# A change to a kernel

A Trainium2 kernel in Tile. Each change is traced through the code before it is run; then its result is given, and at the end why.

## The inputs

The reference program's inputs, by name, type and shape:

~~~text
x: float32 [2, 1024, 256]
cond_2048: float32 [2, 512]
cond_1024: float32 [2, 256]
mask_BxS_ik0: int32 [2, 1024]
mask_BxS_ff1: float32 [2, 1024]
L0_cond_ln_g: float32 [256]
L0_cond_ln_b: float32 [256]
L0_cond_ada_w: float32 [768, 512]
L0_cond_ada_b: float32 [768]
L0_cond_in_proj_w: float32 [1024, 256]
L0_cond_conv_w: float32 [512, 4]
L0_cond_conv_b: float32 [512]
L0_cond_x_proj_w: float32 [96, 512]
L0_cond_dt_proj_w: float32 [512, 64]
L0_cond_dt_proj_b: float32 [512]
L0_cond_A_log: float32 [512, 16]
L0_cond_D_param: float32 [512]
L0_cond_out_proj_w: float32 [256, 512]
L1_cond_norm1_g: float32 [256]
L1_cond_norm1_b: float32 [256]
L1_cond_norm2_g: float32 [256]
L1_cond_norm2_b: float32 [256]
L1_cond_Wx: float32 [512, 256]
L1_cond_bx: float32 [512]
L1_cond_Wz: float32 [512, 256]
L1_cond_bz: float32 [512]
L1_cond_Wf: float32 [256, 512]
L1_cond_bf: float32 [256]
L1_cond_Wada: float32 [768, 512]
L1_cond_bada: float32 [768]
L1_cond_Wc1: float32 [512, 512]
L1_cond_bc1: float32 [512]
L1_cond_Wc2: float32 [512, 512]
L1_cond_bc2: float32 [512]
L1_cond_Wdbc1: float32 [96, 512]
L1_cond_Wdt1: float32 [512, 64]
L1_cond_bdt1: float32 [512]
L1_cond_Alog1: float32 [512, 16]
L1_cond_Dp1: float32 [512]
L1_cond_Wdbc2: float32 [96, 512]
L1_cond_Wdt2: float32 [512, 64]
L1_cond_bdt2: float32 [512]
L1_cond_Alog2: float32 [512, 16]
L1_cond_Dp2: float32 [512]
L2_cond_norm_scale: float32 [256]
L2_cond_norm_bias: float32 [256]
L2_cond_Wq: float32 [256, 256]
L2_cond_bq: float32 [256]
L2_cond_Wk: float32 [256, 256]
L2_cond_bk: float32 [256]
L2_cond_Wv: float32 [256, 256]
L2_cond_bv: float32 [256]
L2_cond_film_emb_W: float32 [512, 512]
L2_cond_film_emb_b: float32 [512]
L2_cond_film_norm_scale: float32 [256]
L2_cond_film_norm_bias: float32 [256]
L2_cond_film_out_W: float32 [256, 256]
L2_cond_film_out_b: float32 [256]
L3_cond_norm_w: float32 [256]
L3_cond_norm_b: float32 [256]
L3_cond_q_w: float32 [256, 256]
L3_cond_q_b: float32 [256]
L3_cond_k_w: float32 [256, 256]
L3_cond_k_b: float32 [256]
L3_cond_v_w: float32 [256, 256]
L3_cond_v_b: float32 [256]
L3_cond_emb_w: float32 [512, 512]
L3_cond_emb_b: float32 [512]
L3_cond_sb_norm_w: float32 [256]
L3_cond_sb_norm_b: float32 [256]
L3_cond_out_w: float32 [256, 256]
L3_cond_out_b: float32 [256]
~~~

## The kernel

This version passes the check below.

~~~python
from contextlib import ExitStack
import concourse.bass as bass
import concourse.tile as tile
from concourse import mybir
from concourse._compat import with_exitstack
from concourse.bass import ts
from concourse.bass_utils import run_bass_kernel_spmd
from concourse.masks import make_identity
F32 = mybir.dt.float32
I32 = mybir.dt.int32
AF = mybir.ActivationFunctionType
ALU = mybir.AluOpType
AX = mybir.AxisListType
B, T, D, DI, N, R = 2, 1024, 256, 512, 16, 64
H, DH = 16, 16
P = 128
NT = T // P
EPS = 1e-5
NEG = -1e30
_COLS = {}
_NCOLS = 0
for _name, _n in (
    ("ln_g0", 2), ("ln_b0", 2), ("ada_b0", 4), ("conv_w", 16), ("conv_b", 4),
    ("dt_b0", 4), ("D0", 4), ("Alog0", 64),
    ("n2g", 2), ("n2b", 2), ("bx", 4), ("bz", 4), ("bc1", 4), ("bc2", 4),
    ("dt_b1", 4), ("dt_b2", 4), ("D1", 4), ("D2", 4), ("Alog1", 64), ("Alog2", 64),
    ("ng2", 2), ("nb2", 2), ("bk2", 2), ("emb_b2", 4), ("fg2", 2), ("fb2", 2),
    ("ng3", 2), ("nb3", 2), ("bq3", 4), ("bk3", 4), ("emb_b3", 4), ("fg3", 2), ("fb3", 2),
    ("mask3", 16),
):
    _COLS[_name] = (_NCOLS, _n)
    _NCOLS += _n
_ROWS = {n: i for i, n in enumerate(("bf1", "bq2", "bv2", "bo2", "bv3", "bo3"))}
@with_exitstack
def kernel_body(ctx: ExitStack, tc: tile.TileContext, a: dict, out: bass.AP):
    nc = tc.nc
    const = ctx.enter_context(tc.tile_pool(name="const", bufs=1))
    wp = ctx.enter_context(tc.tile_pool(name="wp", bufs=1))
    xp = ctx.enter_context(tc.tile_pool(name="xp", bufs=1))
    act = ctx.enter_context(tc.tile_pool(name="act", bufs=19))
    bcp = ctx.enter_context(tc.tile_pool(name="bcp", bufs=2))
    hbp = ctx.enter_context(tc.tile_pool(name="hbp", bufs=4))
    small = ctx.enter_context(tc.tile_pool(name="small", bufs=2))
    dram = ctx.enter_context(tc.tile_pool(name="dram", bufs=2, space=bass.MemoryType.DRAM))
    psA = ctx.enter_context(tc.tile_pool(name="psA", bufs=2, space=bass.MemoryType.PSUM))
    psB = ctx.enter_context(tc.tile_pool(name="psB", bufs=1, space=bass.MemoryType.PSUM))
    psC = ctx.enter_context(tc.tile_pool(name="psC", bufs=2, space=bass.MemoryType.PSUM))
    def abuf(shape=(P, T), dtype=F32):
        return act.tile(list(shape), dtype, tag="act", name="act_t")
    def wide():
        return psA.tile([P, T], F32, tag="wide", name="wide_t")
    def solo():
        return psB.tile([P, T], F32, tag="solo", name="solo_t")
    def bank():
        return psC.tile([P, 512], F32, tag="bank", name="bank_t")
    def hb():
        return hbp.tile([P, T], F32, tag="hb", name="hb_t")
    cols = const.tile([P, _NCOLS], F32, tag="cols", name="cols")
    nc.sync.dma_start(cols, a["cols"])
    cT = const.tile([P, 4, B], F32, tag="cT", name="cT")
    nc.sync.dma_start(cT, a["condT"])
    x = [
        [xp.tile([P, 4, D], F32, tag=f"x{b}{i}", name=f"x{b}{i}") for i in range(2)]
        for b in range(B)
    ]
    for b in range(B):
        for i in range(2):
            nc.sync.dma_start(
                x[b][i], a["x"][b, ts(i, 512), :].rearrange("(t p) d -> p t d", p=P)
            )
    rows = const.tile([1, len(_ROWS) * D], F32, tag="rows", name="rows")
    nc.scalar.dma_start(rows, a["rows"])
    mcol_i = const.tile([P, B * NT], I32, tag="mcol_i", name="mcol_i")
    nc.scalar.dma_start(mcol_i, a["mask_i_cols"])
    ident = const.tile([P, P], F32, tag="ident", name="ident")
    make_identity(nc, ident)
    ones = const.tile([1, P], F32, tag="ones", name="ones")
    nc.gpsimd.memset(ones, 1.0)
    eps = const.tile([P, 1], F32, tag="eps", name="eps")
    nc.gpsimd.memset(eps, EPS)
    one = const.tile([P, 1], F32, tag="one", name="one")
    nc.gpsimd.memset(one, 1.0)
    blk = const.tile([P, P], F32, tag="blk", name="blk")
    nc.gpsimd.memset(blk, 1.0)
    blk3 = blk.rearrange("p (j i) -> p j i", i=DH)
    nc.gpsimd.affine_select(
        out=blk3, in_=blk3, compare_op=ALU.is_ge, fill=0.0, base=0,
        pattern=[[-DH, 8], [0, DH]], channel_multiplier=1,
    )
    nc.gpsimd.affine_select(
        out=blk3, in_=blk3, compare_op=ALU.is_ge, fill=0.0, base=DH - 1,
        pattern=[[DH, 8], [0, DH]], channel_multiplier=-1,
    )
    sel = const.tile([1, P], F32, tag="sel", name="sel")
    nc.gpsimd.memset(sel, 0.0)
    nc.gpsimd.memset(sel.rearrange("p (j i) -> p j i", i=32)[:, :, 17:18], 1.0)
    keep = const.tile([P, B * NT], F32, tag="keep", name="keep")
    nc.vector.tensor_scalar(keep, mcol_i, 1.0, None, ALU.not_equal)
    def col(name, i=0, n=1):
        at, size = _COLS[name]
        assert i + n <= size
        return cols[:, at + i : at + i + n]
    def row(name):
        return rows[:, ts(_ROWS[name], D)]
    negA = []
    for i in range(3):
        t = const.tile([P, 64], F32, tag=f"negA{i}", name=f"negA{i}")
        nc.scalar.activation(t, col(f"Alog{i}", 0, 64), AF.Exp)
        nc.vector.tensor_scalar_mul(t, t, -1.0)
        negA.append(t)
    sc = const.tile([P, 4, B], F32, tag="sc", name="sc")
    nc.scalar.activation(sc, cT, AF.Silu)
    scb = abuf((P, 4, B, P))
    nc.vector.tensor_copy(scb, sc.unsqueeze(3).to_broadcast([P, 4, B, P]))
    def load_k(name, width):
        tiles = []
        for k in range(4):
            t = abuf((P, width))
            nc.scalar.dma_start(t, a[name][ts(k, P), :])
            tiles.append(t)
        return tiles
    def cond_cols(w, bias, n):
        o = const.tile([P, n, B], F32, tag=f"cc_{bias}", name=f"cc_{bias}")
        ps = bank()
        for c in range(n):
            for k in range(4):
                nc.tensor.matmul(
                    ps[:, c * B : (c + 1) * B], w[k][:, ts(c, P)], sc[:, k, :],
                    start=(k == 0), stop=(k == 3),
                )
        nc.vector.tensor_tensor(
            o, ps[:, : n * B].rearrange("p (c b) -> p c b", b=B),
            col(bias, 0, n).unsqueeze(2).to_broadcast([P, n, B]), ALU.add,
        )
        return o
    def cond_rows(w, brow, at, b, name):
        o = const.tile([P, D], F32, tag=name, name=name)
        ps = bank()
        for k in range(4):
            nc.tensor.matmul(
                ps[:, :D], scb[:, k, b, :], w[k][:, at : at + D], start=(k == 0), stop=False
            )
        nc.tensor.matmul(ps[:, :D], ones, brow[:, at : at + D], start=False, stop=True)
        nc.scalar.copy(o, ps[:, :D])
        return o
    def affine(mod, scale_at, shift_at, g, bias, name):
        s = const.tile([P, 2, B], F32, tag=f"{name}s", name=f"{name}s")
        o = const.tile([P, 2, B], F32, tag=f"{name}o", name=f"{name}o")
        for c in range(2):
            nc.vector.tensor_scalar(
                s[:, c, :], mod[:, scale_at + c, :], 1.0, None, ALU.add
            )
            nc.vector.scalar_tensor_tensor(
                o[:, c, :], s[:, c, :], col(bias, c), mod[:, shift_at + c, :], ALU.mult, ALU.add
            )
            nc.vector.tensor_scalar(s[:, c, :], s[:, c, :], col(g, c), None, ALU.mult)
        return s, o
    brow0 = abuf((1, 3 * D))
    nc.scalar.dma_start(brow0, a["ada_row0"])
    w = load_k("ada_w0", 3 * D)
    s0, o0 = affine(cond_cols(w, "ada_b0", 4), 2, 0, "ln_g0", "ln_b0", "aff0")
    gate0 = [cond_rows(w, brow0, 2 * D, b, f"gate0_{b}") for b in range(B)]
    def weight(name, tag, k, width):
        t = wp.tile([P, k, width], F32, tag=tag, name=f"w_{name}")
        nc.sync.dma_start(t, a[name].rearrange("(k p) m -> p k m", p=P))
        return t
    def weight64(name, tag):
        t = wp.tile([R, DI], F32, tag=tag, name=f"w_{name}")
        nc.sync.dma_start(t, a[name])
        return t
    w_in = weight("in_w", "wA", 2, 2 * DI)
    w_xp0 = weight("xp_w0", "xp0", 4, R + 2 * N)
    w_dt0 = weight64("dt_w0", "dt0")
    w_out0 = weight("out_w0", "wB", 4, D)
    w_xz = weight("xz_w", "wC", 2, 2 * DI)
    w_c1 = weight("c1_w", "c1", 4, DI)
    w_c2 = weight("c2_w", "c2", 4, DI)
    w_xp1 = weight("xp_w1", "xp1", 4, R + 2 * N)
    w_dt1 = weight64("dt_w1", "dt1")
    w_xp2 = weight("xp_w2", "xp2", 4, R + 2 * N)
    w_dt2 = weight64("dt_w2", "dt2")
    w_f = weight("f_w", "wf", 4, D)
    brow1 = abuf((1, 3 * D))
    nc.scalar.dma_start(brow1, a["ada_row1"])
    w = load_k("ada_w1", 3 * D)
    g1 = abuf((P, 2, D))
    nc.scalar.dma_start(g1[:, 0, :], a["norm1_g"].partition_broadcast(P))
    nc.scalar.dma_start(g1[:, 1, :], a["norm1_b"].partition_broadcast(P))
    s1, o1, gate1 = [], [], []
    for b in range(B):
        o = cond_rows(w, brow1, 0, b, f"shift1_{b}")
        s = cond_rows(w, brow1, D, b, f"scale1_{b}")
        gate1.append(cond_rows(w, brow1, 2 * D, b, f"gate1_{b}"))
        t = small.tile([P, D], F32, tag="t", name="t")
        nc.vector.tensor_scalar(s, s, 1.0, None, ALU.add)
        nc.vector.tensor_tensor(t, s, g1[:, 1, :], ALU.mult)
        nc.vector.tensor_tensor(o, o, t, ALU.add)
        nc.vector.tensor_tensor(s, s, g1[:, 0, :], ALU.mult)
        s1.append(s)
        o1.append(o)
    w = load_k("emb_w2", 2 * D)
    s2, o2 = affine(cond_cols(w, "emb_b2", 4), 0, 2, "fg2", "fb2", "aff2")
    w = load_k("emb_w3", 2 * D)
    s3, o3 = affine(cond_cols(w, "emb_b3", 4), 0, 2, "fg3", "fb3", "aff3")
    def normed(src):
        mv = small.tile([P, NT, 2], F32, tag="mv", name="mv")
        for t in range(NT):
            st = small.tile([P, 6], F32, tag="st", name="st", bufs=4)
            nc.vector.bn_stats(st, src[t // 4][:, t % 4, :])
            nc.vector.bn_aggr(mv[:, t, :], st)
        rstd = small.tile([P, NT], F32, tag="rstd", name="rstd")
        nc.scalar.activation(rstd, mv[:, :, 1], AF.Sqrt, bias=eps)
        nc.vector.reciprocal(rstd, rstd)
        res = []
        for i in range(2):
            o = abuf((P, 4, D))
            for j in range(4):
                t = 4 * i + j
                nc.vector.tensor_scalar(
                    o[:, j, :], src[i][:, j, :], mv[:, t, 0:1], rstd[:, t : t + 1],
                    ALU.subtract, ALU.mult,
                )
            res.append(o)
        return res
    def channels(src, func, scale, bias):
        res = [abuf() for _ in range(2)]
        for i in range(2):
            for c in range(2):
                ps = bank()
                for j in range(4):
                    nc.tensor.transpose(ps[:, ts(j, P)], src[i][:, j, ts(c, P)], ident)
                nc.scalar.activation(
                    res[c][:, ts(i, 512)], ps, func, bias=bias(c), scale=scale(c)
                )
        return res
    def project(w, wat, src, m, ch):
        ps = bank()
        n = len(src)
        for k in range(n):
            nc.tensor.matmul(
                ps, w[:, k, wat + m * P : wat + (m + 1) * P], src[k][:, ts(ch, 512)],
                start=(k == 0), stop=(k == n - 1),
            )
        return ps
    def by_position(w, src, t2, bias=None):
        ps = bank().rearrange("p (t d) -> p t d", t=2)
        n = len(src)
        for i in range(2):
            for k in range(n):
                nc.tensor.matmul(
                    ps[:, i, :], src[k][:, ts(2 * t2 + i, P)], w[:, k, :],
                    start=(k == 0), stop=(bias is None and k == n - 1),
                )
            if bias is not None:
                nc.tensor.matmul(ps[:, i, :], ones, row(bias), start=False, stop=True)
        return ps
    def twice(v):
        return v.unsqueeze(1).to_broadcast([P, 2, D])
    def ssm(u, w_xp, w_dt, dt_b, nA, Dp, rev, finish):
        dbl = abuf((R + 2 * N, T))
        for ch in range(2):
            ps = bank()
            for k in range(4):
                nc.tensor.matmul(
                    ps[: R + 2 * N, :], w_xp[:, k, :], u[k][:, ts(ch, 512)],
                    start=(k == 0), stop=(k == 3),
                )
            nc.scalar.copy(dbl[:, ts(ch, 512)], ps[: R + 2 * N, :])
        bc_d = dram.tile([2 * N, T], F32, tag="bc_d", name="bc_d")
        nc.sync.dma_start(bc_d, dbl[R : R + 2 * N, :])
        bc_n = bc_d.rearrange("(k n) t -> k n t", k=2)
        dt = [None] * 4
        dtu = [None] * 4
        for d in range(4):
            dt[d], dtu[d] = abuf(), abuf()
            for ch in range(2):
                ps = bank()
                nc.tensor.matmul(
                    ps, w_dt[:, ts(d, P)], dbl[:R, ts(ch, 512)], start=True, stop=True
                )
                nc.scalar.activation(dt[d][:, ts(ch, 512)], ps, AF.Abs, bias=col(dt_b, d))
                nc.vector.tensor_scalar(
                    dtu[d][:, ts(ch, 512)], ps, col(dt_b, d), 0.0, ALU.add, ALU.max
                )
            nc.scalar.activation(dt[d], dt[d], AF.Exp, scale=-1.0)
        for d in range(4):
            nc.scalar.activation(dt[d], dt[d], AF.Ln, bias=one)
            nc.vector.tensor_tensor(dt[d], dt[d], dtu[d], ALU.add)
            nc.vector.tensor_tensor(dtu[d], dt[d], u[d], ALU.mult)
        for pair in range(2):
            ys = [wide() for _ in range(2)]
            for n in range(N):
                bc = bcp.tile([P, 2, T], F32, tag="bc", name="bc")
                nc.sync.dma_start(bc, bc_n[:, n, :].partition_broadcast(P))
                for j in range(2):
                    d = 2 * pair + j
                    dA = solo()
                    nc.scalar.activation(
                        dA, dt[d], AF.Exp, scale=nA[:, d * N + n : d * N + n + 1]
                    )
                    dBu = hb()
                    nc.gpsimd.tensor_tensor(dBu, dtu[d], bc[:, 0, :], ALU.mult)
                    h = hb()
                    if rev:
                        nc.vector.tensor_tensor_scan(
                            h[:, ::-1], dA[:, ::-1], dBu[:, ::-1], 0.0, ALU.mult, ALU.add
                        )
                    else:
                        nc.vector.tensor_tensor_scan(h, dA, dBu, 0.0, ALU.mult, ALU.add)
                    nc.vector.tensor_tensor(h, h, bc[:, 1, :], ALU.mult)
                    for ch in range(2):
                        nc.tensor.matmul(
                            ys[j][:, ts(ch, 512)], ident, h[:, ts(ch, 512)],
                            start=(n == 0), stop=(n == N - 1),
                        )
            for j in range(2):
                d = 2 * pair + j
                nc.vector.scalar_tensor_tensor(
                    u[d], u[d], col(Dp, d), ys[j], ALU.mult, ALU.add
                )
                finish(d, u[d])
    def layer0(b):
        xn = channels(
            normed(x[b]), AF.Identity,
            lambda c: s0[:, c, b : b + 1], lambda c: o0[:, c, b : b + 1],
        )
        u = []
        for m in range(4):
            xin = abuf()
            for ch in range(2):
                nc.scalar.copy(xin[:, ts(ch, 512)], project(w_in, 0, xn, m, ch))
            t = abuf()
            nc.vector.tensor_scalar(t, xin, col("conv_w", 4 * m + 3), None, ALU.mult)
            for j in range(1, 4):
                nc.vector.scalar_tensor_tensor(
                    t[:, j:], xin[:, : T - j], col("conv_w", 4 * m + 3 - j), t[:, j:],
                    ALU.mult, ALU.add,
                )
            nc.scalar.activation(t, t, AF.Silu, bias=col("conv_b", m))
            u.append(t)
        sz = []
        for m in range(4):
            t = abuf()
            for ch in range(2):
                nc.scalar.activation(
                    t[:, ts(ch, 512)], project(w_in, DI, xn, m, ch), AF.Silu
                )
            sz.append(t)
        def finish(d, y):
            nc.gpsimd.tensor_tensor(y, y, sz[d], ALU.mult)
        ssm(u, w_xp0, w_dt0, "dt_b0", negA[0], "D0", False, finish)
        for t2 in range(NT // 2):
            ps = by_position(w_out0, u, t2)
            t = small.tile([P, 2, D], F32, tag="t2", name="t2")
            nc.vector.tensor_tensor(t, ps, twice(gate0[b]), ALU.mult)
            xs = x[b][t2 // 2][:, ts(t2 % 2, 2), :]
            nc.gpsimd.tensor_tensor(xs, xs, t, ALU.add)
    def layer1(b):
        skip = normed(x[b])
        for i in range(2):
            for j in range(2):
                v = skip[i][:, ts(j, 2), :]
                nc.vector.tensor_tensor(v, v, twice(s1[b]), ALU.mult)
                nc.gpsimd.tensor_tensor(v, v, twice(o1[b]), ALU.add)
        xn = channels(
            normed(skip), AF.Identity, lambda c: col("n2g", c), lambda c: col("n2b", c)
        )
        mz, am, z1, z2 = [], [], [], []
        for m in range(4):
            t = abuf()
            for ch in range(2):
                nc.scalar.activation(
                    t[:, ts(ch, 512)], project(w_xz, DI, xn, m, ch), AF.Identity,
                    bias=col("bz", m),
                )
            mz.append(t)
        for m in range(4):
            t = abuf()
            for ch in range(2):
                nc.scalar.activation(
                    t[:, ts(ch, 512)], project(w_xz, 0, xn, m, ch), AF.Silu, bias=col("bx", m)
                )
            am.append(t)
        for z, wz, bz in ((z1, w_c1, "bc1"), (z2, w_c2, "bc2")):
            for m in range(4):
                t = abuf()
                for ch in range(2):
                    nc.scalar.activation(
                        t[:, ts(ch, 512)], project(wz, 0, mz, m, ch), AF.Identity,
                        bias=col(bz, m),
                    )
                z.append(t)
        ssm(z1, w_xp1, w_dt1, "dt_b1", negA[1], "D1", False, lambda d, y: None)
        def finish(d, y):
            nc.gpsimd.tensor_tensor(y, y, z1[d], ALU.add)
            nc.gpsimd.tensor_tensor(y, y, am[d], ALU.mult)
        ssm(z2, w_xp2, w_dt2, "dt_b2", negA[2], "D2", True, finish)
        for t2 in range(NT // 2):
            ps = by_position(w_f, z2, t2, "bf1")
            v = skip[t2 // 2][:, ts(t2 % 2, 2), :]
            t = small.tile([P, 2, D], F32, tag="t2", name="t2")
            nc.vector.tensor_tensor(t, ps, v, ALU.add)
            nc.vector.tensor_tensor(t, t, twice(gate1[b]), ALU.mult)
            xs = x[b][t2 // 2][:, ts(t2 % 2, 2), :]
            nc.gpsimd.tensor_tensor(xs, xs, t, ALU.add)
    def stylize(b, y, s, o, w_o, bias, last):
        hT = channels(
            normed(y), AF.Silu, lambda c: s[:, c, b : b + 1], lambda c: o[:, c, b : b + 1]
        )
        for t2 in range(NT // 2):
            ps = by_position(w_o, hT, t2, bias)
            xs = x[b][t2 // 2][:, ts(t2 % 2, 2), :]
            nc.vector.tensor_tensor(xs, xs, ps, ALU.add)
            if last:
                nc.sync.dma_start(
                    out[b, ts(t2, 2 * P), :].rearrange("(t p) d -> p t d", p=P), xs
                )
    def layer2(b, w2):
        xn = channels(
            normed(x[b]), AF.Identity, lambda c: col("ng2", c), lambda c: col("nb2", c)
        )
        mneg_i = abuf((P, T), I32)
        nc.sync.dma_start(mneg_i, a["mask_i"][b].partition_broadcast(P))
        mneg = abuf()
        nc.vector.tensor_scalar(mneg, mneg_i, 1.0, NEG, ALU.is_equal, ALU.mult)
        kp = [abuf((P, 4, D)) for _ in range(2)]
        for c in range(2):
            kT = abuf()
            for ch in range(2):
                nc.vector.scalar_tensor_tensor(
                    kT[:, ts(ch, 512)], project(w2, D, xn, c, ch), col("bk2", c),
                    mneg[:, ts(ch, 512)], ALU.add, ALU.add,
                )
            mx = small.tile([P, 1], F32, tag="kmx", name="kmx")
            nc.vector.tensor_reduce(mx, kT, AX.X, ALU.max, negate=True)
            sm = small.tile([P, 1], F32, tag="ksm", name="ksm")
            nc.scalar.activation(kT, kT, AF.Exp, bias=mx, accum_out=sm)
            nc.vector.reciprocal(sm, sm)
            nc.vector.tensor_scalar(kT, kT, sm, None, ALU.mult)
            for i in range(2):
                ps = bank()
                for j in range(4):
                    nc.tensor.transpose(ps[:, ts(j, P)], kT[:, ts(4 * i + j, P)], ident)
                nc.scalar.copy(
                    kp[i][:, :, ts(c, P)], ps.rearrange("p (t d) -> p t d", t=4)
                )
        vp = [abuf((P, 4, D)) for _ in range(2)]
        for t2 in range(NT // 2):
            ps = by_position(w2[:, :, 2 * D : 3 * D], xn, t2, "bv2")
            for i in range(2):
                t = 2 * t2 + i
                nc.vector.tensor_scalar(
                    vp[t // 4][:, t % 4, :], ps[:, i, :],
                    keep[:, b * NT + t : b * NT + t + 1], None, ALU.mult,
                )
        qT = [abuf() for _ in range(2)]
        rq = small.tile([P, NT, H], F32, tag="rq", name="rq")
        for t2 in range(NT // 2):
            ps = by_position(w2[:, :, 0:D], xn, t2, "bq2")
            pv = ps.rearrange("p t (h e) -> p (t h) e", e=DH)
            mx = small.tile([P, 2 * H], F32, tag="qmx", name="qmx")
            nc.vector.tensor_reduce(mx, pv, AX.X, ALU.max)
            q = small.tile([P, 2, D], F32, tag="t2", name="t2")
            qv = q.rearrange("p t (h e) -> p (t h) e", e=DH)
            nc.vector.tensor_tensor(
                qv, pv, mx.unsqueeze(2).to_broadcast([P, 2 * H, DH]), ALU.subtract
            )
            nc.scalar.activation(q, q, AF.Exp)
            rv = rq[:, ts(t2, 2), :].rearrange("p t h -> p (t h)")
            nc.vector.tensor_reduce(rv, qv, AX.X, ALU.add)
            nc.vector.reciprocal(rv, rv)
            ps = bank()
            for c in range(2):
                for i in range(2):
                    nc.tensor.transpose(ps[:, ts(2 * c + i, P)], q[:, i, ts(c, P)], ident)
            for c in range(2):
                nc.scalar.copy(qT[c][:, ts(t2, 256)], ps[:, ts(c, 256)])
        at = small.tile([P, 2, P], F32, tag="at", name="at")
        for c in range(2):
            ps = bank()
            for t in range(NT):
                nc.tensor.matmul(
                    ps[:, :P], vp[t // 4][:, t % 4, ts(c, P)], kp[t // 4][:, t % 4, ts(c, P)],
                    start=(t == 0), stop=(t == NT - 1),
                )
            nc.vector.tensor_tensor(at[:, c, :], ps[:, :P], blk, ALU.mult)
        y = [abuf((P, 4, D)) for _ in range(2)]
        for t2 in range(NT // 2):
            ps = bank()
            for i in range(2):
                for c in range(2):
                    nc.tensor.matmul(
                        ps[:, ts(2 * i + c, P)], qT[c][:, ts(2 * t2 + i, P)], at[:, c, :],
                        start=True, stop=True,
                    )
            nc.vector.tensor_tensor(
                y[t2 // 2][:, ts(t2 % 2, 2), :].rearrange("p t (h e) -> p (t h) e", e=DH),
                ps.rearrange("p (h e) -> p h e", e=DH),
                rq[:, ts(t2, 2), :].rearrange("p t h -> p (t h)").unsqueeze(2)
                .to_broadcast([P, 2 * H, DH]),
                ALU.mult,
            )
        stylize(b, y, s2, o2, w2[:, :, 3 * D :], "bo2", False)
    def layer3(b, w_qk, w_vo):
        xn = channels(
            normed(x[b]), AF.Identity, lambda c: col("ng3", c), lambda c: col("nb3", c)
        )
        mrow = abuf((1, T))
        nc.sync.dma_start(mrow, a["mask_f"][b : b + 1, :])
        nc.vector.tensor_scalar(mrow, mrow, 1.0, 1e6, ALU.subtract, ALU.mult)
        va = []
        for t2 in range(NT // 2):
            v = abuf((P, 2, H, 32))
            nc.gpsimd.memset(v, 0.0)
            nc.gpsimd.memset(v[:, :, :, DH : DH + 1], 1.0)
            ps = by_position(w_vo[:, :, 0:D], xn, t2, "bv3")
            for i in range(2):
                nc.vector.tensor_scalar(
                    v[:, i, :, 0:DH], ps[:, i, :].rearrange("p (h e) -> p h e", e=DH),
                    col("mask3", b * NT + 2 * t2 + i), None, ALU.mult,
                )
            va.append(v)
        ya = []
        for g in range(4):
            qa, ka = abuf(), abuf()
            for ch in range(2):
                nc.scalar.activation(
                    qa[:, ts(ch, 512)], project(w_qk, 0, xn, g, ch), AF.Identity,
                    bias=col("bq3", g),
                )
                ps = bank()
                for k in range(2):
                    nc.tensor.matmul(
                        ps, w_qk[:, k, 512 + g * P : 512 + (g + 1) * P], xn[k][:, ts(ch, 512)],
                        start=(k == 0), stop=False,
                    )
                nc.tensor.matmul(ps, sel, mrow[:, ts(ch, 512)], start=False, stop=True)
                nc.scalar.activation(
                    ka[:, ts(ch, 512)], ps, AF.Identity, bias=col("bk3", g)
                )
            mx = abuf((P, NT, P))
            nc.gpsimd.memset(mx, 0.0)
            for t in range(NT):
                for jp in range(2):
                    pair = [wide() for _ in range(2)]
                    for ch in range(2):
                        for i in range(2):
                            j = 2 * jp + i
                            r = slice(32 * j, 32 * j + 32)
                            nc.tensor.matmul(
                                pair[i][:, ts(ch, 512)], qa[r, ts(t, P)], ka[r, ts(ch, 512)],
                                start=True, stop=True,
                            )
                    for i in range(2):
                        at = 32 * (2 * jp + i) + DH
                        nc.vector.tensor_reduce(
                            mx[:, t, at : at + 1], pair[i], AX.X, ALU.max
                        )
            for ch in range(2):
                ps = bank()
                for t in range(4):
                    nc.tensor.transpose(ps[:, ts(t, P)], mx[:, 4 * ch + t, :], ident)
                nc.vector.tensor_tensor(
                    qa[:, ts(ch, 512)], qa[:, ts(ch, 512)], ps, ALU.subtract
                )
            av = solo()
            for t in range(NT):
                for ch in range(2):
                    pair = [wide() for _ in range(2)]
                    for j in range(4):
                        r = slice(32 * j, 32 * j + 32)
                        nc.tensor.matmul(
                            pair[j // 2][:, ts(j % 2, 512)], ka[r, ts(t, P)],
                            qa[r, ts(ch, 512)], start=True, stop=True,
                        )
                    es = [hb() for _ in range(2)]
                    for e, ps in zip(es, pair):
                        nc.scalar.activation(e, ps, AF.Exp)
                    for j in range(4):
                        nc.tensor.matmul(
                            av[32 * j : 32 * j + 32, ts(ch, 512)],
                            va[t // 2][:, t % 2, 4 * g + j, :], es[j // 2][:, ts(j % 2, 512)],
                            start=(t == 0), stop=(t == NT - 1),
                        )
            yg = abuf()
            nc.scalar.copy(yg, av)
            ya.append(yg)
        y = [abuf((P, 4, D)) for _ in range(2)]
        for t in range(NT):
            ps = bank()
            for g in range(4):
                nc.tensor.transpose(ps[:, ts(g, P)], ya[g][:, ts(t, P)], ident)
            pv = ps.rearrange("p (h e) -> p h e", e=32)
            rs = small.tile([P, H, 1], F32, tag="rs", name="rs")
            nc.vector.reciprocal(rs, pv[:, :, DH : DH + 1])
            nc.vector.tensor_tensor(
                y[t // 4][:, t % 4, :].rearrange("p (h e) -> p h e", e=DH),
                pv[:, :, 0:DH], rs.to_broadcast([P, H, DH]), ALU.mult,
            )
        stylize(b, y, s3, o3, w_vo[:, :, D:], "bo3", True)
    for b in range(B):
        layer0(b)
    for b in range(B):
        layer1(b)
    w2 = weight("w2", "wC", 2, 4 * D)
    for b in range(B):
        layer2(b, w2)
    w_qk = weight("qk_w3", "wA", 2, 2 * DI)
    w_vo = weight("vo_w3", "wB", 2, 2 * D)
    for b in range(B):
        layer3(b, w_qk, w_vo)
def _layout(i):
    import numpy as np
    f = {k: np.asarray(v) for k, v in i.items()}
    def cols(v):
        return v.reshape(-1, P).T
    def cols2(v):
        return v.reshape(-1, P, v.shape[1]).transpose(1, 0, 2).reshape(P, -1)
    def heads(v, const_at=None):
        o = np.zeros((*v.shape[:-1], H, 32), v.dtype)
        o[..., :DH] = v.reshape(*v.shape[:-1], H, DH)
        if const_at is not None:
            o[..., const_at] = 1.0
        return o.reshape(*v.shape[:-1], H * 32)
    by_name = {
        "ln_g0": cols(f["L0_cond_ln_g"]), "ln_b0": cols(f["L0_cond_ln_b"]),
        "ada_b0": cols(f["L0_cond_ada_b"][: 2 * D]),
        "conv_w": cols2(f["L0_cond_conv_w"]), "conv_b": cols(f["L0_cond_conv_b"]),
        "dt_b0": cols(f["L0_cond_dt_proj_b"]), "D0": cols(f["L0_cond_D_param"]),
        "Alog0": cols2(f["L0_cond_A_log"]),
        "n2g": cols(f["L1_cond_norm2_g"]), "n2b": cols(f["L1_cond_norm2_b"]),
        "bx": cols(f["L1_cond_bx"]), "bz": cols(f["L1_cond_bz"]),
        "bc1": cols(f["L1_cond_bc1"]), "bc2": cols(f["L1_cond_bc2"]),
        "dt_b1": cols(f["L1_cond_bdt1"]), "dt_b2": cols(f["L1_cond_bdt2"]),
        "D1": cols(f["L1_cond_Dp1"]), "D2": cols(f["L1_cond_Dp2"]),
        "Alog1": cols2(f["L1_cond_Alog1"]), "Alog2": cols2(f["L1_cond_Alog2"]),
        "ng2": cols(f["L2_cond_norm_scale"]), "nb2": cols(f["L2_cond_norm_bias"]),
        "bk2": cols(f["L2_cond_bk"]), "emb_b2": cols(f["L2_cond_film_emb_b"]),
        "fg2": cols(f["L2_cond_film_norm_scale"]), "fb2": cols(f["L2_cond_film_norm_bias"]),
        "ng3": cols(f["L3_cond_norm_w"]), "nb3": cols(f["L3_cond_norm_b"]),
        "bq3": cols(heads(f["L3_cond_q_b"], 17)), "bk3": cols(heads(f["L3_cond_k_b"], 16)),
        "emb_b3": cols(f["L3_cond_emb_b"]),
        "fg3": cols(f["L3_cond_sb_norm_w"]), "fb3": cols(f["L3_cond_sb_norm_b"]),
        "mask3": cols(f["mask_BxS_ff1"].reshape(-1)),
    }
    rows = {
        "bf1": f["L1_cond_bf"], "bq2": f["L2_cond_bq"], "bv2": f["L2_cond_bv"],
        "bo2": f["L2_cond_film_out_b"], "bv3": f["L3_cond_v_b"], "bo3": f["L3_cond_out_b"],
    }
    arrays = {
        "x": f["x"],
        "condT": f["cond_2048"].T.reshape(4, P, B).transpose(1, 0, 2),
        "cols": np.concatenate([by_name[n] for n in _COLS], axis=1),
        "rows": np.concatenate([rows[n] for n in _ROWS])[None, :],
        "mask_i": f["mask_BxS_ik0"],
        "mask_i_cols": cols(f["mask_BxS_ik0"].reshape(-1)),
        "mask_f": f["mask_BxS_ff1"],
        "ada_w0": f["L0_cond_ada_w"].T, "ada_row0": f["L0_cond_ada_b"][None, :],
        "ada_w1": f["L1_cond_Wada"].T, "ada_row1": f["L1_cond_bada"][None, :],
        "norm1_g": f["L1_cond_norm1_g"], "norm1_b": f["L1_cond_norm1_b"],
        "emb_w2": f["L2_cond_film_emb_W"], "emb_w3": f["L3_cond_emb_w"],
        "in_w": f["L0_cond_in_proj_w"].T, "xp_w0": f["L0_cond_x_proj_w"].T,
        "dt_w0": f["L0_cond_dt_proj_w"].T, "out_w0": f["L0_cond_out_proj_w"].T,
        "xz_w": np.concatenate([f["L1_cond_Wx"].T, f["L1_cond_Wz"].T], axis=1),
        "c1_w": f["L1_cond_Wc1"].T, "c2_w": f["L1_cond_Wc2"].T,
        "xp_w1": f["L1_cond_Wdbc1"].T, "dt_w1": f["L1_cond_Wdt1"].T,
        "xp_w2": f["L1_cond_Wdbc2"].T, "dt_w2": f["L1_cond_Wdt2"].T,
        "f_w": f["L1_cond_Wf"].T,
        "w2": np.concatenate(
            [f["L2_cond_Wq"], f["L2_cond_Wk"], f["L2_cond_Wv"], f["L2_cond_film_out_W"]], axis=1
        ),
        "qk_w3": np.concatenate([heads(f["L3_cond_q_w"]), heads(f["L3_cond_k_w"])], axis=1),
        "vo_w3": np.concatenate([f["L3_cond_v_w"], f["L3_cond_out_w"]], axis=1),
    }
    return {k: np.ascontiguousarray(v) for k, v in arrays.items()}
def kernel(**inputs):
    import concourse.bacc as bacc
    nc = bacc.Bacc("TRN2", target_bir_lowering=False, num_devices=1)
    arrays = _layout(inputs)
    aps = {
        k: nc.dram_tensor(f"in_{k}", v.shape, mybir.dt.from_np(v.dtype), kind="ExternalInput").ap()
        for k, v in arrays.items()
    }
    out = nc.dram_tensor("out", (B, T, D), F32, kind="ExternalOutput").ap()
    with tile.TileContext(nc) as tc:
        kernel_body(tc, aps, out)
    r = run_bass_kernel_spmd(nc, [{f"in_{k}": v for k, v in arrays.items()}], core_ids=[0])
    return r.results[0]["out"]
~~~

## The check

Each version is built for the chip and then run in the instruction-level simulator with its race detector on. The run must end, and the outputs must be finite and agree with the reference within bounds. A version can fail by a data race, a semaphore race, a deadlock, NaN or inf, wrong values, a read of memory that it has not written, or a refusal by the build. The simulator fills memory that was never written with NaN and refuses most reads of bytes that still belong to an earlier tile. Tile gives a tile its slot at its first write; tiles of one tag take their slots in the order in which the code first writes them, while other ready work may be reordered; a deadlock over slots is found when the kernel is built.

## Change 1, to the kernel above

~~~diff
--- before.py
+++ after.py
@@ -15,6 +15,8 @@
 H, DH = 16, 16
 P = 128
 NT = T // P
+NS, DS = 4, 32
+NK = N // NS
 EPS = 1e-5
 NEG = -1e30
 _COLS = {}
@@ -37,20 +39,18 @@
     const = ctx.enter_context(tc.tile_pool(name="const", bufs=1))
     wp = ctx.enter_context(tc.tile_pool(name="wp", bufs=1))
     xp = ctx.enter_context(tc.tile_pool(name="xp", bufs=1))
-    act = ctx.enter_context(tc.tile_pool(name="act", bufs=19))
-    bcp = ctx.enter_context(tc.tile_pool(name="bcp", bufs=2))
+    act = ctx.enter_context(tc.tile_pool(name="act", bufs=15))
+    bcp = ctx.enter_context(tc.tile_pool(name="bcp", bufs=1))
+    spread = ctx.enter_context(tc.tile_pool(name="spread", bufs=3))
     hbp = ctx.enter_context(tc.tile_pool(name="hbp", bufs=4))
     small = ctx.enter_context(tc.tile_pool(name="small", bufs=2))
     dram = ctx.enter_context(tc.tile_pool(name="dram", bufs=2, space=bass.MemoryType.DRAM))
-    psA = ctx.enter_context(tc.tile_pool(name="psA", bufs=2, space=bass.MemoryType.PSUM))
-    psB = ctx.enter_context(tc.tile_pool(name="psB", bufs=1, space=bass.MemoryType.PSUM))
+    psA = ctx.enter_context(tc.tile_pool(name="psA", bufs=3, space=bass.MemoryType.PSUM))
     psC = ctx.enter_context(tc.tile_pool(name="psC", bufs=2, space=bass.MemoryType.PSUM))
     def abuf(shape=(P, T), dtype=F32):
         return act.tile(list(shape), dtype, tag="act", name="act_t")
     def wide():
         return psA.tile([P, T], F32, tag="wide", name="wide_t")
-    def solo():
-        return psB.tile([P, T], F32, tag="solo", name="solo_t")
     def bank():
         return psC.tile([P, 512], F32, tag="bank", name="bank_t")
     def hb():
@@ -94,6 +94,11 @@
     sel = const.tile([1, P], F32, tag="sel", name="sel")
     nc.gpsimd.memset(sel, 0.0)
     nc.gpsimd.memset(sel.rearrange("p (j i) -> p j i", i=32)[:, :, 17:18], 1.0)
+    fold = const.tile([P, DS], F32, tag="fold", name="fold")
+    for j in range(NS):
+        nc.gpsimd.tensor_copy(
+            fold[j * DS : (j + 1) * DS, :], ident[j * DS : (j + 1) * DS, j * DS : (j + 1) * DS]
+        )
     keep = const.tile([P, B * NT], F32, tag="keep", name="keep")
     nc.vector.tensor_scalar(keep, mcol_i, 1.0, None, ALU.not_equal)
     def col(name, i=0, n=1):
@@ -160,26 +165,17 @@
     w = load_k("ada_w0", 3 * D)
     s0, o0 = affine(cond_cols(w, "ada_b0", 4), 2, 0, "ln_g0", "ln_b0", "aff0")
     gate0 = [cond_rows(w, brow0, 2 * D, b, f"gate0_{b}") for b in range(B)]
-    def weight(name, tag, k, width):
-        t = wp.tile([P, k, width], F32, tag=tag, name=f"w_{name}")
+    def weight(name, k, width):
+        t = wp.tile(
+            [P, k, width], F32, tag=f"w{k * width}", name=f"w_{name}",
+            bufs=1 if k * width < 512 else 2,
+        )
         nc.sync.dma_start(t, a[name].rearrange("(k p) m -> p k m", p=P))
         return t
-    def weight64(name, tag):
-        t = wp.tile([R, DI], F32, tag=tag, name=f"w_{name}")
+    def weight64(name):
+        t = wp.tile([R, DI], F32, tag="dt", name=f"w_{name}")
         nc.sync.dma_start(t, a[name])
         return t
-    w_in = weight("in_w", "wA", 2, 2 * DI)
-    w_xp0 = weight("xp_w0", "xp0", 4, R + 2 * N)
-    w_dt0 = weight64("dt_w0", "dt0")
-    w_out0 = weight("out_w0", "wB", 4, D)
-    w_xz = weight("xz_w", "wC", 2, 2 * DI)
-    w_c1 = weight("c1_w", "c1", 4, DI)
-    w_c2 = weight("c2_w", "c2", 4, DI)
-    w_xp1 = weight("xp_w1", "xp1", 4, R + 2 * N)
-    w_dt1 = weight64("dt_w1", "dt1")
-    w_xp2 = weight("xp_w2", "xp2", 4, R + 2 * N)
-    w_dt2 = weight64("dt_w2", "dt2")
-    w_f = weight("f_w", "wf", 4, D)
     brow1 = abuf((1, 3 * D))
     nc.scalar.dma_start(brow1, a["ada_row1"])
     w = load_k("ada_w1", 3 * D)
@@ -268,58 +264,83 @@
             nc.scalar.copy(dbl[:, ts(ch, 512)], ps[: R + 2 * N, :])
         bc_d = dram.tile([2 * N, T], F32, tag="bc_d", name="bc_d")
         nc.sync.dma_start(bc_d, dbl[R : R + 2 * N, :])
-        bc_n = bc_d.rearrange("(k n) t -> k n t", k=2)
-        dt = [None] * 4
-        dtu = [None] * 4
+        bcs = []
+        for w in range(2):
+            bc = bcp.tile([P, NK, T], F32, tag=f"bc{w}", name=f"bc{w}")
+            for k in range(NK):
+                at = w * N + k * NS
+                nc.scalar.dma_start(
+                    bc[:, k, :],
+                    bc_d[at : at + NS, :].unsqueeze(1).to_broadcast([NS, DS, T]),
+                )
+            bcs.append(bc)
+        dt_d = dram.tile([2, DI, T], F32, tag="dt_d", name="dt_d")
+        nc.scalar.preload_act_table_set("natural_log_exp_and_others")
         for d in range(4):
-            dt[d], dtu[d] = abuf(), abuf()
+            dt = spread.tile([P, T], F32, tag="sp0", name="dt")
+            dtu = spread.tile([P, T], F32, tag="sp1", name="dtu")
             for ch in range(2):
                 ps = bank()
                 nc.tensor.matmul(
                     ps, w_dt[:, ts(d, P)], dbl[:R, ts(ch, 512)], start=True, stop=True
                 )
-                nc.scalar.activation(dt[d][:, ts(ch, 512)], ps, AF.Abs, bias=col(dt_b, d))
+                nc.scalar.activation(dt[:, ts(ch, 512)], ps, AF.Abs, bias=col(dt_b, d))
                 nc.vector.tensor_scalar(
-                    dtu[d][:, ts(ch, 512)], ps, col(dt_b, d), 0.0, ALU.add, ALU.max
-                )
-            nc.scalar.activation(dt[d], dt[d], AF.Exp, scale=-1.0)
+                    dtu[:, ts(ch, 512)], ps, col(dt_b, d), 0.0, ALU.add, ALU.max
+                )
+            nc.scalar.activation(dt, dt, AF.Exp, scale=-1.0)
+            nc.scalar.activation(dt, dt, AF.Ln, bias=one)
+            nc.vector.tensor_tensor(dt, dt, dtu, ALU.add)
+            nc.sync.dma_start(dt_d[0, ts(d, P), :], dt)
+            nc.vector.tensor_tensor(dtu, dt, u[d], ALU.mult)
+            nc.sync.dma_start(dt_d[1, ts(d, P), :], dtu)
         for d in range(4):
-            nc.scalar.activation(dt[d], dt[d], AF.Ln, bias=one)
-            nc.vector.tensor_tensor(dt[d], dt[d], dtu[d], ALU.add)
-            nc.vector.tensor_tensor(dtu[d], dt[d], u[d], ALU.mult)
-        for pair in range(2):
-            ys = [wide() for _ in range(2)]
-            for n in range(N):
-                bc = bcp.tile([P, 2, T], F32, tag="bc", name="bc")
-                nc.sync.dma_start(bc, bc_n[:, n, :].partition_broadcast(P))
-                for j in range(2):
-                    d = 2 * pair + j
-                    dA = solo()
-                    nc.scalar.activation(
-                        dA, dt[d], AF.Exp, scale=nA[:, d * N + n : d * N + n + 1]
-                    )
-                    dBu = hb()
-                    nc.gpsimd.tensor_tensor(dBu, dtu[d], bc[:, 0, :], ALU.mult)
-                    h = hb()
-                    if rev:
-                        nc.vector.tensor_tensor_scan(
-                            h[:, ::-1], dA[:, ::-1], dBu[:, ::-1], 0.0, ALU.mult, ALU.add
+            ys = wide()
+            for half in range(2):
+                sp = []
+                for c in (2 * half, 2 * half + 1):
+                    pair = []
+                    for w in range(2):
+                        t = spread.tile([P, T], F32, tag=f"sp{w}", name=f"sp{w}")
+                        nc.sync.dma_start(
+                            t,
+                            dt_d[w, d * P + c * DS : d * P + (c + 1) * DS, :]
+                            .unsqueeze(0).to_broadcast([NS, DS, T]),
                         )
-                    else:
-                        nc.vector.tensor_tensor_scan(h, dA, dBu, 0.0, ALU.mult, ALU.add)
-                    nc.vector.tensor_tensor(h, h, bc[:, 1, :], ALU.mult)
-                    for ch in range(2):
-                        nc.tensor.matmul(
-                            ys[j][:, ts(ch, 512)], ident, h[:, ts(ch, 512)],
-                            start=(n == 0), stop=(n == N - 1),
+                        pair.append(t)
+                    sp.append(pair)
+                for k in range(NK):
+                    for i in range(2):
+                        c = 2 * half + i
+                        dt_s, dtu_s = sp[i]
+                        dA = wide()
+                        nc.scalar.activation(
+                            dA, dt_s, AF.Exp,
+                            scale=nA[:, (4 * d + c) * NK + k : (4 * d + c) * NK + k + 1],
                         )
-            for j in range(2):
-                d = 2 * pair + j
-                nc.vector.scalar_tensor_tensor(
-                    u[d], u[d], col(Dp, d), ys[j], ALU.mult, ALU.add
-                )
-                finish(d, u[d])
+                        dBu = hb()
+                        nc.gpsimd.tensor_tensor(dBu, dtu_s, bcs[0][:, k, :], ALU.mult)
+                        hC = hb()
+                        h = hC if k == NK - 1 else dA
+                        if rev:
+                            nc.vector.tensor_tensor_scan(
+                                h[:, ::-1], dA[:, ::-1], dBu[:, ::-1], 0.0, ALU.mult, ALU.add
+                            )
+                        else:
+                            nc.vector.tensor_tensor_scan(h, dA, dBu, 0.0, ALU.mult, ALU.add)
+                        eng = nc.gpsimd if k == NK - 1 else nc.vector
+                        eng.tensor_tensor(hC, h, bcs[1][:, k, :], ALU.mult)
+                        for ch in range(2):
+                            nc.tensor.matmul(
+                                ys[c * DS : (c + 1) * DS, ts(ch, 512)], fold,
+                                hC[:, ts(ch, 512)], start=(k == 0), stop=(k == NK - 1),
+                            )
+            nc.vector.scalar_tensor_tensor(
+                u[d], u[d], col(Dp, d), ys, ALU.mult, ALU.add
+            )
+            finish(d, u[d])
     def layer0(b):
+        w_in = weight("in_w", 2, 2 * DI)
         xn = channels(
             normed(x[b]), AF.Identity,
             lambda c: s0[:, c, b : b + 1], lambda c: o0[:, c, b : b + 1],
@@ -348,7 +369,8 @@
             sz.append(t)
         def finish(d, y):
             nc.gpsimd.tensor_tensor(y, y, sz[d], ALU.mult)
-        ssm(u, w_xp0, w_dt0, "dt_b0", negA[0], "D0", False, finish)
+        ssm(u, weight("xp_w0", 4, R + 2 * N), weight64("dt_w0"), "dt_b0", negA[0], "D0", False, finish)
+        w_out0 = weight("out_w0", 4, D)
         for t2 in range(NT // 2):
             ps = by_position(w_out0, u, t2)
             t = small.tile([P, 2, D], F32, tag="t2", name="t2")
@@ -365,6 +387,7 @@
         xn = channels(
             normed(skip), AF.Identity, lambda c: col("n2g", c), lambda c: col("n2b", c)
         )
+        w_xz = weight("xz_w", 2, 2 * DI)
         mz, am, z1, z2 = [], [], [], []
         for m in range(4):
             t = abuf()
@@ -381,7 +404,8 @@
                     t[:, ts(ch, 512)], project(w_xz, 0, xn, m, ch), AF.Silu, bias=col("bx", m)
                 )
             am.append(t)
-        for z, wz, bz in ((z1, w_c1, "bc1"), (z2, w_c2, "bc2")):
+        for z, wz, bz in ((z1, "c1_w", "bc1"), (z2, "c2_w", "bc2")):
+            wz = weight(wz, 4, DI)
             for m in range(4):
                 t = abuf()
                 for ch in range(2):
@@ -390,11 +414,12 @@
                         bias=col(bz, m),
                     )
                 z.append(t)
-        ssm(z1, w_xp1, w_dt1, "dt_b1", negA[1], "D1", False, lambda d, y: None)
+        ssm(z1, weight("xp_w1", 4, R + 2 * N), weight64("dt_w1"), "dt_b1", negA[1], "D1", False, lambda d, y: None)
         def finish(d, y):
             nc.gpsimd.tensor_tensor(y, y, z1[d], ALU.add)
             nc.gpsimd.tensor_tensor(y, y, am[d], ALU.mult)
-        ssm(z2, w_xp2, w_dt2, "dt_b2", negA[2], "D2", True, finish)
+        ssm(z2, weight("xp_w2", 4, R + 2 * N), weight64("dt_w2"), "dt_b2", negA[2], "D2", True, finish)
+        w_f = weight("f_w", 4, D)
         for t2 in range(NT // 2):
             ps = by_position(w_f, z2, t2, "bf1")
             v = skip[t2 // 2][:, ts(t2 % 2, 2), :]
@@ -563,7 +588,7 @@
                 nc.vector.tensor_tensor(
                     qa[:, ts(ch, 512)], qa[:, ts(ch, 512)], ps, ALU.subtract
                 )
-            av = solo()
+            av = wide()
             for t in range(NT):
                 for ch in range(2):
                     pair = [wide() for _ in range(2)]
@@ -602,11 +627,11 @@
         layer0(b)
     for b in range(B):
         layer1(b)
-    w2 = weight("w2", "wC", 2, 4 * D)
+    w2 = weight("w2", 2, 4 * D)
     for b in range(B):
         layer2(b, w2)
-    w_qk = weight("qk_w3", "wA", 2, 2 * DI)
-    w_vo = weight("vo_w3", "wB", 2, 2 * D)
+    w_qk = weight("qk_w3", 2, 2 * DI)
+    w_vo = weight("vo_w3", 2, 2 * D)
     for b in range(B):
         layer3(b, w_qk, w_vo)
 def _layout(i):
@@ -616,6 +641,9 @@
         return v.reshape(-1, P).T
     def cols2(v):
         return v.reshape(-1, P, v.shape[1]).transpose(1, 0, 2).reshape(P, -1)
+    def states(v):
+        o = v.reshape(DI // DS, DS, NK, NS).transpose(3, 1, 0, 2)
+        return o.reshape(P, -1)
     def heads(v, const_at=None):
         o = np.zeros((*v.shape[:-1], H, 32), v.dtype)
         o[..., :DH] = v.reshape(*v.shape[:-1], H, DH)
@@ -627,13 +655,13 @@
         "ada_b0": cols(f["L0_cond_ada_b"][: 2 * D]),
         "conv_w": cols2(f["L0_cond_conv_w"]), "conv_b": cols(f["L0_cond_conv_b"]),
         "dt_b0": cols(f["L0_cond_dt_proj_b"]), "D0": cols(f["L0_cond_D_param"]),
-        "Alog0": cols2(f["L0_cond_A_log"]),
+        "Alog0": states(f["L0_cond_A_log"]),
         "n2g": cols(f["L1_cond_norm2_g"]), "n2b": cols(f["L1_cond_norm2_b"]),
         "bx": cols(f["L1_cond_bx"]), "bz": cols(f["L1_cond_bz"]),
         "bc1": cols(f["L1_cond_bc1"]), "bc2": cols(f["L1_cond_bc2"]),
         "dt_b1": cols(f["L1_cond_bdt1"]), "dt_b2": cols(f["L1_cond_bdt2"]),
         "D1": cols(f["L1_cond_Dp1"]), "D2": cols(f["L1_cond_Dp2"]),
-        "Alog1": cols2(f["L1_cond_Alog1"]), "Alog2": cols2(f["L1_cond_Alog2"]),
+        "Alog1": states(f["L1_cond_Alog1"]), "Alog2": states(f["L1_cond_Alog2"]),
         "ng2": cols(f["L2_cond_norm_scale"]), "nb2": cols(f["L2_cond_norm_bias"]),
         "bk2": cols(f["L2_cond_bk"]), "emb_b2": cols(f["L2_cond_film_emb_b"]),
         "fg2": cols(f["L2_cond_film_norm_scale"]), "fb2": cols(f["L2_cond_film_norm_bias"]),
~~~

### Trace

1. Hunks in order.
   - `NS, DS, NK` = 4, 32, 4.
   - Pools: act 19→15 slots, bcp 2→1, new `spread` (3), psA 2→3; psB and `solo` are gone.
   - `fold` [128,32] is built on gpsimd from `ident`.
   - `weight` and `weight64` share tags by size, and loads move to their point of use.
   - `ssm` is rewritten: partition = state*32+channel, B/C rows and dt/dtu spread through DRAM, dA in `wide`, sums into quadrants of `ys`.
   - layer0 and layer1 load weights locally; layer3 has `av = wide()`.
   - The host gains `states`, used for the three Alog arrays.

2. SBUF bytes per partition.
   - const: cols 314*4=1256, rows 6144, four 512-byte tiles 2048, negA 768, eight [P,256] rows 8192, fold 128, small ones about 450; about 18,990.
   - xp 16,384. act 15*4096=61,440.
   - wp: w2048 two of 8192, w1024 two of 4096, w384 1536, dt 2048; 28,160.
   - bcp 2*16,384=32,768. spread 2*3*4096=24,576. hbp 16,384. small about 10,050.
   - Sum about 208,750. The Trainium skill's SBUF page gives about 208 KiB usable, 212,992. About 4.2 KB remain, so space holds.

3. PSUM: psA 3 tiles of 2 banks, psC 2 of 1 bank: 8 banks, all of them.

4. Is the state layout consistent? `states` gives axes (block, chan, k, s) → (s, chan, block, k), so partition 32s+chan, column 4*block+k. The kernel reads `(4 * d + c) * NK + k`, block 4d+c. For d=3, c=3, k=3 this is column 63 of 64. The bc rows start at `w * N + k * NS`, so state n=4k+s; k=3, w=1 reads rows 28..31 of 32. The dt rows repeat four times over 32 channels. `fold` sums partitions 32s+m into m. All four agree.

5. Do the starts on `ys` clear each other? `ys[c * DS : (c + 1) * DS, ts(ch, 512)]` has one quadrant and one bank per group, with start at k=0. On trn2 the clear covers the bank times the quadrants written, by the Trainium skill's PSUM page. Four c values are four quadrants; closed by `start=(k == 0)` per c.

6. Operand legality. The scan with h = dA writes fp32 in place over PSUM with one PSUM input. The Vector multiply reads dA from PSUM and bc from SBUF. At k=3, h = hC, so `nc.gpsimd` sees only SBUF. The added broadcast DMAs pair a [4,32,T] source with a [128,T] target: equal element counts; whether the builder accepts the differing ranks, and whether `preload_act_table_set` exists, is not printed.

7. `wide` slots in ssm. First writes: dA0, then ys (first matmul), then dA1. dA2 waits for dA0, released by the hC multiply, which needs only hb slots. hb (4) cycles dBu, hC and is freed by scan and matmul. No cycle. Layer3: pair0, pair1, then av takes the third; the next pair waits only for the Exp reads. That closes too.

8. Weight tags: in layer1 c2_w takes xz_w's slot after the `am` projects; the single w384 and dt slots wait for the previous ssm, whose work does not depend on the new load. Fine. `spread`: each tag has 3 slots with two needed per half; DRAM tiles are tracked like the previous bc_d.

9. act slots, 15. layer0: xn 2, u 4, sz 4 = 10, then u, sz, dbl = 9. Fits. Prologue: scb, brow1, four w, g1 = 7. Fits.

10. act slots in layer1, order of first writes:
    - `skip = normed(x[b])`: 2, read at the very end by `v = skip[t2 // 2]...`.
    - The second normed 2 and xn 2: 6, then 4.
    - mz 4: 8. am 4: 12. After the last am project xn is free: 10 (skip 2, mz 4, am 4).
    - z1 4: 14.
    - z2[0]: 15, all slots taken. z2[1] needs a sixteenth.

11. Can any of the fifteen be released? Each z2[m] is written from `project(wz, 0, mz, m, ch)`, which reads all four mz tiles, so mz stays live until z2[3] is computed. am[d] and z1[d] are read in `finish` of the second ssm, which needs z2. skip is read after that. z2[0] is itself input to that ssm. Nothing is free.

12. Could other ready work help? ssm(z1) needs `dbl = abuf(...)`, first written after z2[1] in this tag, so it cannot start; even finished, it would leave z1 live for `finish`. Delaying am would not save it: skip 2, xn 2, mz 4, z1 4, z2 4 = 16, still above 15.

13. Does this count fit the passing version with 19? The z phase peaks at skip 2 + mz 4 + am 4 + z1 4 + z2 4 = 18, fitting. Its ssm wants 14 + dbl + 8 = 23 if all dt/dtu coexist, above 19. That looks like a contradiction, but at dt[2] the held count is 14 + dbl + dt/dtu of d=0,1 = 19; pair 0 uses only other tags for new tiles, so it runs, and frees four. So 19 works. In the new ssm, dt and dtu moved to `spread`, so it needs 14+1 = 15, which matches the new `bufs=15`. The z phase, with mz still live, needs 18 and is not covered.

14. layer2 and layer3: layer3's last g holds xn 2, mrow 1, va 4, ya 3, qa, ka, mx = 13, plus yg 14. These fit.

15. Weighing. The arithmetic, quadrants and operand rules close. The slot shortage in layer1 is certain on every schedule: z2[1] waits for a slot, mz's release waits for z2[1..3]. Rank mismatch or the preload call could be refused earlier, but no printed line shows it. The forecast is a deadlock over act slots, found when the kernel is built.

Verdict before the run: it deadlocks (chance of passing: 4 in 100).

### Result

The version deadlocked.

~~~text
DeadlockException: Deadlock detected!
Tile w_xp_w2_3288 (needed by I-3289, InstDMACopy from kernel.py::173) is waiting for a slot of tag 'w384' of pool 'wp' (bufs=1); all of that tag's slots are held by w_xp_w1_2545.
Tile w_dt_w2_3290 (needed by I-3291, InstDMACopy from kernel.py::177) is waiting for a slot of tag 'dt' of pool 'wp' (bufs=1); all of that tag's slots are held by w_dt_w1_2547.
Tile w_vo_w3_6737 (needed by I-6738, InstDMACopy from kernel.py::173) is waiting for a slot of tag 'w1024' of pool 'wp' (bufs=2); all of that tag's slots are held by w_f_w_4039, w_f_w_5887.
Tile w_c1_w_4285 (needed by I-4286, InstDMACopy from kernel.py::173) is waiting for a slot of tag 'w2048' of pool 'wp' (bufs=2); all of that tag's slots are held by w_c2_w_2491, w_xz_w_4211.
Tile act_t_2506 (needed by I-2512, InstActivation from kernel.py::412) is waiting for a slot of tag 'act' of pool 'act' (bufs=15); all of that tag's slots are held by act_t_2281, act_t_2286, act_t_2365, act_t_2374, act_t_2383, act_t_2392, act_t_2401, act_t_2410, act_t_2419, act_t_2428, act_t_2439, act_t_2452, act_t_2465, act_t_2478, act_t_2493.
Tile bank_t_2520 (needed by I-2521, InstMatmult from kernel.py::236) is waiting for a slot of tag 'bank' of pool 'psC' (bufs=2); all of that tag's slots are held by bank_t_2507, bank_t_2513.
If the tiles on a line above must be live at the same time, raise bufs= for their tag or give some of them another tag.
  line 713, in kernel: with tile.TileContext(nc) as tc:
~~~

## Trying a fix

Steps 10 and 11 found this: `act_t_2506` at line 412 is `z2[1]`, the sixteenth claim on `bufs=15`. The other five waits follow behind it. A repair must house `mz` elsewhere; `bc0`, idle until `ssm(z1)`, has exactly its size.

~~~diff
--- before.py
+++ after.py
@@ -390,6 +390,7 @@
         w_xz = weight("xz_w", 2, 2 * DI)
         mz, am, z1, z2 = [], [], [], []
+        mzs = bcp.tile([P, NK, T], F32, tag="bc0", name="mzs")
         for m in range(4):
-            t = abuf()
+            t = mzs[:, m, :]
             for ch in range(2):
                 nc.scalar.activation(
~~~

The act peak becomes skip 2, am 4, z1 4, z2 4 and dbl 1: exactly 15, with no spare. SBUF does not grow. In program order `mzs` is last read before `ssm(z1)` writes `bc0`, and the previous ssm has finished with that slot before `mzs` is written, so no cycle arises. The message came from leaving the tile context, so the code was traced through; a numerical or race fault in the new ssm could still appear. Chance of passing: 80 in 100.

The patched version passed the check.

The pass confirms that, with `mz` held in `bc0`, the `act` tiles fit in `bufs=15`, and that the rewritten ssm gives right values in the simulator; the patched version was not run on a chip. It cures the fault and keeps the whole change. The sentence that a repair "must house `mz` elsewhere" is too strong: by count, holding `am` outside `act` until `finish` would also bring the z phase down to 14 tiles, though that was not tried. With the patch `mzs` cannot be written until the previous ssm has made its last read of `bc0`, and the `bc0` load for `ssm(z1)` waits until the last `c2_w` projection has read `mzs`.

## Why change 1 failed

Tile gives a tile its slot at its first write, in code order within a tag, and a slot comes free only after the last use of the tile that holds it; the check states the first part, and the deadlock message shows the wait. Before the change 19 slots covered the 18 tiles that layer1 holds while `z2` is written. The new ssm's saving came after that phase.

On a chip. The build stops while the instructions are being ordered, so no program exists and nothing reaches a chip.

The trace in hindsight. Steps 10 and 11 decided it, and step 12 rightly shows that delaying `am` alone would still need 16.

Step 14 is false in "plus yg 14". In the last g the copy into `yg` follows every matmul into `av`, and these depend on the reads of `qa`, `ka`, `mx` and `va`; `xn` and `mrow` were read earlier still. What must be held at that write is ya 3 and yg, which is 4. The verdict does not rest on it.

The doubts of steps 6 and 15, differing DMA ranks and `preload_act_table_set`, are settled by the run of the patched version: it keeps both as the change wrote them, and it built and passed.

To carry over. When a pool's `bufs` is lowered because one phase needs fewer tiles, count the live tiles of that tag in every other phase too, above all where each new tile reads a whole set of old ones that therefore cannot be released.
